# A change to a kernel

A Trainium2 kernel in raw Bass. Each change is traced through the code before it is run; then its result is given, and at the end why.

## The inputs

The reference program's inputs, by name, type and shape:

~~~text
x: float32 [8, 512, 288]
cond_1152: float32 [8, 288]
L0_cond_P: float32 [288, 64]
L0_cond_W: float32 [2016, 288]
L0_cond_b: float32 [2016]
L1_cond_w_adaln: float32 [288, 1728]
L1_cond_b_adaln: float32 [1728]
L1_cond_w_qkv: float32 [288, 864]
L1_cond_b_qkv: float32 [864]
L1_cond_w_proj: float32 [288, 288]
L1_cond_b_proj: float32 [288]
L1_cond_w_gate: float32 [288, 4]
L1_cond_w1: float32 [4, 288, 1152]
L1_cond_b1: float32 [4, 1152]
L1_cond_w2: float32 [4, 1152, 288]
L1_cond_b2: float32 [4, 288]
~~~

## The kernel

This version passes the check below. Parts that the changes do not touch are left out, as marked.

~~~python
from contextlib import ExitStack
import concourse.bass as bass
from concourse import mybir
F32 = mybir.dt.float32
F32R = mybir.dt.float32r
BF16 = mybir.dt.bfloat16
ALU = mybir.AluOpType
ACT = mybir.ActivationFunctionType
AX = mybir.AxisListType
NB, T, C = 8, 512, 288
NT = T // 128
D = 64
CH = 96
NCH = C // CH
NH = 16
HD = C // NH
# ... lines 17 to 23 left out
NE = 4
# ... lines 25 to 28 left out
VW = 20
# ... lines 30 to 38 left out
def build(nc, x, condT, P, WT, bU, w_adaln, b_adaln, w_qkv, b_qkv, w_proj, b_proj, w_gate, w1, b1T, w2, b2, out):
# ... lines 40 to 43 left out
    qk_d = nc.dram_tensor("qk_scratch", (2 * NH, NPART, HD, T), BF16).ap()
    xn_d = nc.dram_tensor("xn_scratch", (NB, 128, 5, T), F32).ap()
    with ExitStack() as ctx:
        def sb(name, shape, dt=F32, c=ctx):
            return c.enter_context(nc.sbuf_tensor(name, shape, dt))
        def sem(name):
            return ctx.enter_context(nc.semaphore(name))
        R = [ctx.enter_context(nc.psum_tensor(f"ringR{k}", [128, 512], F32)) for k in range(2)]
        ST = [ctx.enter_context(nc.psum_tensor(f"ringS{k}", [128, 2, 512], F32)) for k in range(2)]
        OB = [ctx.enter_context(nc.psum_tensor(f"bankO{k}", [128, 512], F32)) for k in range(2)]
        bank = [R[0][:], R[1][:], ST[0][:, 0], ST[0][:, 1], ST[1][:, 0], ST[1][:, 1], OB[0][:], OB[1][:]]
        ident = sb("ident", [128, 128])
# ... lines 56 to 60 left out
        ab = ctx.enter_context(ExitStack())
        wqh = sb("wqh", [128, 3, 3 * C], F32R, ab)
        wql = sb("wql", [128, 2, 3 * C], F32R, ab)
        wp = sb("wp", [CH, NCH, C], F32, ab)
        wgh = sb("wgh", [128, 3, NE], F32R, ab)
        wgl = sb("wgl", [128, 2, NE], F32R, ab)
        b2s = sb("b2s", [NE, C], F32, ab)
# ... lines 68 to 120 left out
        Qs = sb("Qs", [128, NH, T], BF16, ab)
        Ks = sb("Ks", [128, NH, T], BF16, ab)
        PT = sb("PT", [128, 2, NT, T], F32, ab)
        Va = sb("Va", [128, NT, NH, VW], F32, ab)
# ... lines 125 to 130 stand in the diff
        rstd = sb("rstd", [128, 2, NT], F32, ab)
        xh = sb("xh", [128, NT, XW], F32, ab)
        F = sb("F", [128, 3, T], F32, ab)
        Hh = sb("Hh", [128, 3, T], F32R, ab)
        Hl = sb("Hl", [128, 2, T], F32R, ab)
        Nh = sb("Nh", [128, 3, T], F32R, ab)
        Nl = sb("Nl", [128, 2, T], F32R, ab)
        QF = sb("QF", [128, 2, T], F32, ab)
        prt = sb("prt", [128, 2, NPART, T], BF16, ab)
        mx = sb("mx", [128, NT, NH // NT, NT], F32, ab)
# ... lines 141 to 149 stand in the diff
        modn = sb("modn", [128, 12], F32, ab)
        yt = sb("yt", [128, 2, C], F32, ab)
        lg = sb("lg", [128, NT, NE], F32, ab)
        k1 = sb("k1", [128, NT, NE], F32, ab)
        k2 = sb("k2", [128, NT, NE], F32, ab)
# ... lines 155 to 161 stand in the diff
        w1h = sb("w1h", [128, HT, 3, 128], F32R)
        w1l = sb("w1l", [128, HT, 2, 128], F32R)
        w2h = sb("w2h", [128, HT, C], F32R)
        w2l = sb("w2l", [128, HT, C], F32R)
        b1s = sb("b1s", [128, NE * HT])
        xn = sb("xn", [128, 2, 5, T], F32R)
        gc = sb("gc", [128, 2, C])
        GF = sb("GF", [128, 3, T])
        Gh = sb("Gh", [128, 3, T], F32R)
        Gl = sb("Gl", [128, 3, T], F32R)
# ... lines 172 to 174 left out
 lr_ready p_sq sq_ready rotm p_rot rot_ready rot_out
 qrE qrD sigma upd a0 V_ready XT_ready p_Y Y_ready p_X p_U U_ready
# ... lines 177 to 183 stand in the diff
        S = {n: sem(n) for n in names}
        qin = [sem(f"qk_in_quad{k}") for k in range(4)]
# ... lines 186 to 193 left out
        block = ctx.enter_context(nc.Block())
        def fixed(i, n):
# ... lines 196 to 201 stand in the diff
            return (R[0][:], R[1][:], OB[0][:], OB[1][:])[t]
        def wait_apart(engine, sem, value):
            engine.wait_ge(sem, value)
            engine.sem_inc(S["apart"], 1)
        def bc(ap, shape):
            return ap.to_broadcast(shape)
        @block.sync
        def _(sp):
# ... lines 210 to 230 left out
            sp.dma_start(wp[:], w_proj.rearrange("(t p) n -> p t n", p=CH)).then_inc(S["ld_misc"], 16)
            sp.dma_start(b2s[:], b2).then_inc(S["ld_misc"], 16)
            for m in range(MT):
                sp.dma_start(bqk[0:MROWS[m], m:m + 1],
                             b_qkv[m * HP * HD:m * HP * HD + MROWS[m]].rearrange("(p o) -> p o", o=1)).then_inc(S["ld_misc"], 16)
# ... lines 236 to 256 left out
            def load_front(i):
                if not (isinstance(i, int) and i == 0):
                    wait_apart(sp, S["xrot"], i * NT)
# ... lines 260 to 262 left out
                sp.dma_start(xin[:], x[i].rearrange("(t p) c -> p t c", p=128)).then_inc(S["ld_x"], 16)
                sp.dma_start(rot[:], rot_d[i]).then_inc(S["ld_rot"], 16)
# ... lines 265 to 271 stand in the diff
            def store_parts(i):
                for m in range(MT):
                    wait_apart(sp, S["qkl"], i * MT + m + 1)
                    n = MROWS[m] // HD
                    for p in range(NPART):
                        sp.dma_start(qk_d[m * HP:m * HP + n, p], prt[0:MROWS[m], m % 2, p, :]).then_inc(parts_out[m % 2], 16)
            def load_quad(i, q):
# ... lines 279 to 281 left out
                if not (isinstance(i, int) and i == 0):
                    wait_apart(sp, S["st_ps"], (i - 1) * 32 + 8 * q + 8)
                h = 4 * q
                for stack, base, groups in ((Ks, NH, ((0, 3, 0), (3, 2, 0), (5, 1, 0))), (Qs, 0, None)):
                    if groups:
                        for g, n, p in groups:
                            src = qk_d[base + h:base + h + 4, p:p + n].rearrange("h p d t -> (p d) h t")
                            sp.dma_start(stack[g * HD:(g + n) * HD, h:h + 4, :], src).then_inc(qin[q], 16)
                    else:
                        for g, p in enumerate((0, 0, 0, 1, 1, 2)):
                            src = qk_d[base + h:base + h + 4, p].rearrange("h d t -> d h t")
                            sp.dma_start(stack[g * HD:(g + 1) * HD, h:h + 4, :], src).then_inc(qin[q], 16)
            def load_max(i, q):
                wait_apart(sp, S["mT_sb"], i * 4 + q + 1)
                sp.dma_start(Qs[KROWS:KROWS + NPART, 4 * q:4 * q + 4, :], mTs[:, q % 2, :]).then_inc(m_in[q % 2], 16)
            def store_xn(i):
                sp.wait_ge(S["nHi"], i * 4 + 4)
                wait_apart(sp, S["nLo"], i * 2 + 2)
                sp.dma_start(xn_d[i, :, 0:2, :], Nh[:, 0:2, :].bitcast(F32)).then_inc(S["xn_out"], 16)
# ... lines 301 to 311 stand in the diff
                    load_quad(i, 2)
# ... lines 313 to 335 stand in the diff
            sp.dma_start(b1s[:], b1T).then_inc(S["ld_b1"], 16)
            def load_expert(e):
# ... lines 338 to 375 left out
        def _(pool):
# ... lines 377 to 417 left out
            pool.tensor_tensor(dg[:], bc(ident[0:NB, 0:NB].unsqueeze(2), [NB, NB, NSQ + 1]),
                               bc(fs[:].unsqueeze(1), [NB, NB, NSQ + 1]), ALU.mult).then_inc(S["expm_pool"], 1)
# ... lines 420 to 422 left out
            for t in range(NSQ):
# ... lines 424 to 432 left out
                pool.tensor_tensor(L[:], RR[:], bc(fsb[:, :, t:t + 1], [D, NB, D]), ALU.mult).then_inc(S["pch"], 1)
                pool.tensor_tensor(LT[:], RT[:], bc(fsb[:, :, t:t + 1], [D, NB, D]), ALU.mult).then_inc(S["pch"], 1)
# ... lines 435 to 440 left out
            pool.tensor_tensor(RT[:], RT[:], bc(ident[0:D, 0:D].unsqueeze(1), [D, NB, D]), ALU.subtract).then_inc(S["rotm"], 1)
# ... lines 442 to 444 left out
                pool.wait_ge(gate_out[k], 16 * NB // 2)
            pool.wait_ge(S["p_rot"], NB)
# ... lines 447 to 452 stand in the diff
                wait_apart(pool, chain_sem, i + 1)
                pool.tensor_tensor(rstd[:, k], ve[:, k], nhalf[:], ALU.pow).then_inc(out_sem, 1)
            def split_front(i):
                for c in range(3):
                    rows = 128 if c < 2 else STACK
                    wait_apart(pool, S["hF"], i * 3 + c + 1)
                    if c == 0 and not fixed(i, 0):
                        wait_apart(pool, S["v_ps"], i * NT)
# ... lines 461 to 464 left out
            def last_parts(i):
                for m in range(MT):
                    pool.wait_ge(S["qkm"], i * MT + m + 1)
                    pool.tensor_tensor(prt[0:MROWS[m], m % 2, 2, :], QF[0:MROWS[m], m % 2, :],
                                       prt[0:MROWS[m], m % 2, 1, :], ALU.subtract).then_inc(S["qkl"], 1)
            def split_tail(i):
                for c in range(3):
                    rows = 128 if c < 2 else STACK
                    wait_apart(pool, S["nF"], i * 3 + c + 1)
                    if c == 0 and not fixed(i, 0):
                        pool.wait_ge(S["xn_out"], i * 48)
                        wait_apart(pool, S["gl_ps"], i)
                    pool.tensor_copy(Nh[0:rows, c, :], F[0:rows, c, :]).then_inc(S["nHi"], 1)
# ... lines 478 to 498 stand in the diff
            eps_pow(NB - 1, 1, S["mvn"], S["rstd_n"], S["var_eps2"])
# ... lines 500 to 524 left out
        def _(act):
            act.wait_ge(S["ld_cond"], 16)
            act.activation(eT[:], cT[:], ACT.Exp, scale=-1.0).then_inc(S["e_silu"], 1)
            def side(k):
                if k == 2:
                    act.wait_ge(S["p_mods"], 1)
                    for s in range(4):
                        for c, rows in ((slice(0, 2), 128), (slice(2, 3), STACK)):
                            n = c.stop - c.start
                            src = bank[2][0:rows, s * 24 + c.start * 8:s * 24 + c.stop * 8].rearrange("p (c b) -> p c b", b=NB)
                            dst = modt[0:rows, :, 3 * s + c.start:3 * s + c.stop].rearrange("p b c -> p c b")
# ... lines 536 to 595 left out
            def z_out(i):
                act.wait_ge(S["z_ps"], i + 1)
                act.activation(zT[:], R[1][0:D, :], ACT.Copy).then_inc(S["z_sb"], 1)
            def hT_out(i, nosplit=False):
                act.wait_ge(S["ld_modf"], i * 16 + 16)
                for c in range(3):
                    rows = 128 if c < 2 else STACK
                    act.wait_ge(S["hT_ps"], i * 3 + c + 1)
                    if c == 0 and not fixed(i, 0):
                        act.wait_ge(S["hHi"], i * 4)
                        act.wait_ge(S["hLo"], i * 2)
                        if not fixed(i, 1):
                            act.wait_ge(S["nHi"], (i - 2) * 4)
                            act.wait_ge(S["nLo"], (i - 2) * 2)
                    act.activation(F[0:rows, c, :], R[c % 2][0:rows, :], ACT.Identity, scale=modf[0:rows, 3 + c:4 + c],
                                   bias=modf[0:rows, c:c + 1]).then_inc(S["hF"], 1)
            def qk_out(i):
                for m in range(MT):
                    rows = MROWS[m]
                    act.wait_ge(S["qk_ps"], i * MT + m + 1)
                    if m >= 2:
                        act.wait_ge(S["qkl"], i * MT + (m - 1))
                        act.wait_ge(parts_out[m % 2], parts_stored(i, m - 2))
                    elif not fixed(i, 0):
                        act.wait_ge(S["qkl"], i * MT)
                        act.wait_ge(parts_out[m % 2], parts_stored(i - 1, 4 - m % 2))
                    src = R[(m + 1) % 2][0:rows, :]
                    act.activation(QF[0:rows, m % 2, :], src, ACT.Identity, bias=bqk[0:rows, m:m + 1]).then_inc(S["qkF"], 1)
                    act.activation(prt[0:rows, m % 2, 0, :], src, ACT.Identity, bias=bqk[0:rows, m:m + 1])\
                        .then_inc(S["qkh"], 1)
            def mT_out(i, q):
                act.wait_ge(S["mT_ps"], i * 4 + q + 1)
                if q >= 2 or not fixed(i, 0):
                    act.wait_ge(m_in[q % 2], (i * 2 + q // 2) * 16)
                act.activation(mTs[:, q % 2, :], R[0][0:48, 0:64].bitcast(BF16), ACT.Copy).then_inc(S["mT_sb"], 1)
            def exps(i, h):
# ... lines 632 to 644 stand in the diff
                    rows = 128 if c < 2 else STACK
# ... lines 646 to 652 left out
                    act.activation(F[0:rows, c, :], R[c % 2][0:rows, :], ACT.Identity,
                                   scale=modn[0:rows, 9 + c:10 + c], bias=modn[0:rows, 6 + c:7 + c]).then_inc(S["nF"], 1)
            def gate_exp(i):
                act.wait_ge(S["top"], i + 1)
# ... lines 657 to 686 stand in the diff
            z_out(0)
# ... lines 688 to 699 stand in the diff
            cwT_out(NB - 1)
# ... lines 701 to 703 left out
            def gelus(e, g, later):
                for t in range(HT):
# ... lines 706 to 715 left out
                    act.activation(Gh[:, t % 3, :], GF[:, t % 3, :], ACT.Copy).then_inc(S["ghi"], 1)
# ... lines 717 to 723 left out
        def _(v):
# ... lines 725 to 810 left out
            link(v.reciprocal(dd[:, 1:2], dd[:, 0:1]))
            link(v.tensor_scalar(dd[:, 2:3], dd[:, 1:2], -2.0, None, ALU.mult))
            link(v.tensor_scalar(dd[:, 3:4], dd[:, 1:2], 2.0, None, ALU.mult))
            v.scalar_tensor_tensor(XX[:, 0, :], R[0][0:D, 0:D], dd[:, 2:3], striu[:], ALU.mult, ALU.mult)\
# ... lines 815 to 821 left out
            pu = bank[6][0:CH, 0:NCH * D].rearrange("p (t d) -> p t d", t=NCH)
            v.tensor_scalar(U[:, 1:NCH, :], pu[:, 1:NCH, :], -1.0, None, ALU.mult).then_inc(S["U_ready"], 1)
            v.scalar_tensor_tensor(U[:, 0, :], pu[:, 0, :], -1.0, ident[0:CH, 0:D], ALU.mult, ALU.add).then_inc(S["U_ready"], 1)
            v.tensor_scalar(UT[:, D:C], bank[7][0:D, D:C], -1.0, None, ALU.mult).then_inc(S["U_ready"], 1)
# ... lines 826 to 832 stand in the diff
                    v.wait_ge(S["delta_ps"], i * NT + t + 1)
                    v.tensor_tensor(X2[:, i, t, :], R[t % 2][:, 0:C], xin[:, t, :], ALU.add).then_inc(S["xrot"], 1)
                    wait_apart(v, S["xrot"], i * NT + t + 1)
                    v.bn_stats(st6[:, 0, t, :], X2[:, i, t, :]).then_inc(S["bst"], 1)
                for t in range(NT):
                    wait_apart(v, S["bst"], i * NT + t + 1)
                    v.bn_aggr(mv[:, 0, t, :], st6[:, 0, t, :]).then_inc(S["mvf"], 1)
            def normalise(i, k, ready, done):
                v.wait_ge(ready, i + 1)
                for t in range(NT):
# ... lines 843 to 845 left out
                    v.tensor_scalar(xh[:, t, 256:XW].rearrange("p (r n) -> p r n", r=3),
                                    bc(last.unsqueeze(1), [128, 3, 32]), mv[:, k, t, 0:1], rstd[:, k, t:t + 1],
                                    ALU.subtract, ALU.mult).then_inc(done, 1)
            def norm_front(i):
                if not fixed(i, 0):
                    v.wait_ge(S["hT_ps"], i * 3)
                    if not fixed(i, 1):
                        v.wait_ge(S["nT_ps"], (i - 2) * 3)
                normalise(i, 0, S["rstd_f"], S["xh_f1"])
            def h_lo(i):
                if not (isinstance(i, int) and i == 0):
                    v.wait_ge(S["v_ps"], i * NT)
# ... lines 858 to 860 left out
            def qk_parts(i):
                for m in range(MT):
                    rows, s = MROWS[m], m % 2
                    v.wait_ge(S["qkF"], i * MT + m + 1)
                    v.wait_ge(S["qkh"], i * MT + m + 1)
                    v.tensor_tensor(QF[0:rows, s, :], QF[0:rows, s, :], prt[0:rows, s, 0, :], ALU.subtract)\
                        .then_inc(S["qkr"], 1)
# ... lines 868 to 874 stand in the diff
                                    bv[:].rearrange("p (h d) -> p h d", h=NH), ALU.add).then_inc(S["v_sb"], 1)
            def maxima(i, h):
                q, s = h // 4, h % 4
                for t in range(NT):
                    v.wait_ge(S["s_ps"], i * 64 + (4 * h + t + 1))
                    v.tensor_reduce(mx[:, q, s, t:t + 1], R[t % 2][:], AX.X, ALU.max, negate=True).then_inc(S["smax"], 1)
            def max_parts(i, q):
                v.wait_ge(S["smax"], i * 64 + 16 * (q + 1))
                if q:
                    v.wait_ge(S["mT_ps"], i * 4 + q)
                else:
                    v.wait_ge(S["mT_ps"], i * 4)
                m = mx[:, q].rearrange("p h t -> p (h t)")
                first = i * 16 + 4 * q
                v.tensor_copy(mp[:, 0, :], m).then_inc(S["mparts"], 1)
                v.wait_ge(S["mparts"], first + 1)
                v.tensor_tensor(mr[:], m, mp[:, 0, :], ALU.subtract).then_inc(S["mparts"], 1)
                v.wait_ge(S["mparts"], first + 2)
# ... lines 893 to 908 stand in the diff
                    v.wait_ge(S["proj_ps"], i * NT + t + 1)
                    v.tensor_tensor(yt[:, t % 2, :], R[t % 2][:, 0:C], bp[:], ALU.add).then_inc(S["yg"], 1)
                    v.wait_ge(S["yg"], i * 8 + 2 * t + 1)
                    v.tensor_tensor(yt[:, t % 2, :], yt[:, t % 2, :], gat[:, 0, :], ALU.mult).then_inc(S["yg"], 1)
                    v.wait_ge(S["yg"], i * 8 + 2 * t + 2)
                    v.tensor_tensor(X2[:, i, t, :], X2[:, i, t, :], yt[:, t % 2, :], ALU.add).then_inc(S["x2_1"], 1)
                    wait_apart(v, S["x2_1"], i * NT + t + 1)
                    v.bn_stats(st6[:, 1, t, :], X2[:, i, t, :]).then_inc(S["bst2"], 1)
                for t in range(NT):
                    wait_apart(v, S["bst2"], i * NT + t + 1)
                    v.bn_aggr(mv[:, 1, t, :], st6[:, 1, t, :]).then_inc(S["mvn"], 1)
            def norm_tail(i):
                v.wait_ge(S["nT_ps"], i * 3)
                fronts = i + 3 if not isinstance(i, int) else min(i + 3, NB)
                v.wait_ge(S["hT_ps"], fronts * 3)
                normalise(i, 1, S["rstd_n"], S["xh_n"])
# ... lines 925 to 943 left out
            def top2(i):
                step, n = seq(i, NLG)
                v.wait_ge(S["gl_ps"], i + 1)
                step(v.tensor_copy(lg[:], R[0][:, 0:NT * NE].rearrange("p (t e) -> p t e", t=NT)))
                step(v.tensor_reduce(m12[:, 0, :], lg[:], AX.X, ALU.max))
                step(v.tensor_tensor(l2[:], lg[:], bc(m12[:, 0, :].unsqueeze(2), [128, NT, NE]), ALU.is_equal))
                first_of(step, k1, l2)
                step(v.scalar_tensor_tensor(l2[:], k1[:], -3.0e38, lg[:], ALU.mult, ALU.add))
                step(v.tensor_reduce(m12[:, 1, :], l2[:], AX.X, ALU.max))
                step(v.tensor_tensor(l2[:], l2[:], bc(m12[:, 1, :].unsqueeze(2), [128, NT, NE]), ALU.is_equal))
                first_of(step, k2, l2)
                v.tensor_tensor(m12[:, 2, :], m12[:, 1, :], m12[:, 0, :], ALU.subtract).then_inc(S["top"], 1)
                assert n[0] == NLG
            def weights(i):
                v.wait_ge(S["g_exp"], i + 1)
                w = S["cw_ready"]
                v.tensor_scalar(m12[:, 0, :], m12[:, 3, :], 1.0, None, ALU.add).then_inc(w, 1)
                v.wait_ge(w, i * 6 + 1)
                v.reciprocal(m12[:, 1, :], m12[:, 0, :]).then_inc(w, 1)
                v.wait_ge(w, i * 6 + 2)
                v.tensor_tensor(k2[:], k2[:], bc(m12[:, 3, :].unsqueeze(2), [128, NT, NE]), ALU.mult).then_inc(w, 1)
                v.wait_ge(w, i * 6 + 3)
                v.tensor_tensor(k1[:], k1[:], k2[:], ALU.add).then_inc(w, 1)
                v.wait_ge(w, i * 6 + 4)
                v.tensor_tensor(cw[:, i], k1[:], bc(m12[:, 1, :].unsqueeze(2), [128, NT, NE]), ALU.mult).then_inc(w, 1)
                v.tensor_tensor(lg[:], k1[:], bc(m12[:, 1, :].unsqueeze(2), [128, NT, NE]), ALU.mult).then_inc(w, 1)
            def b2_add(i):
                for t in range(NT):
                    v.wait_ge(S["b2_ps"], i * NT + t + 1)
# ... lines 973 to 1021 stand in the diff
            top2(NB - 1)
            weights(NB - 1)
            b2_add(NB - 1)
# ... lines 1025 to 1054 left out
        def _(pe):
            mm = pe.matmul
            def side(k):
                if k == 2:
                    pe.wait_ge(S["ld_wad"], 16 * 26)
                    pe.wait_ge(S["s_silu"], 3)
                    for s, sec in enumerate((0, 1, 3, 4)):
                        for c in range(3):
                            rows = 128 if c < 2 else STACK
                            dst = bank[2][0:rows, s * 24 + c * 8:s * 24 + c * 8 + 8]
# ... lines 1065 to 1198 left out
            def f_xT(i):
                pe.wait_ge(S["ld_x"], i * 16 + 16)
                transposed(i, xin, CH, S["xT_ps"], S["xT_sb"])
            def f_z(i):
                pe.wait_ge(S["xT_sb"], i * 3 + 3)
                r = ring(1, S["z_sb"], i + 1)
                for c in range(NCH):
                    last = mm(r[0:D, :], U[:, c, :], xT[:, c, :], start=(c == 0), stop=(c == NCH - 1))
                last.then_inc(S["z_ps"], 1)
            def f_delta(i):
                pe.wait_ge(S["z_sb"], i + 1)
                pe.wait_ge(S["ld_rot"], i * 16 + 16)
                for t in range(NT):
                    r = ring(t, S["xrot"], i * NT + t + 1)
                    mm(r[:, 0:C], zT[:, t * 128:(t + 1) * 128], rot[:], start=True, stop=True).then_inc(S["delta_ps"], 1)
            def f_hT(i):
                pe.wait_ge(S["xh_f1"], i * 8 + 8)
                transposed(i, xh, 128, S["hT_ps"], S["hF"])
            def f_qk(i):
                pe.wait_ge(S["hHi"], i * 4 + 4)
                pe.wait_ge(S["hLo"], i * 2 + 2)
                for m in range(MT):
# ... lines 1221 to 1223 left out
                    split_mm(r[0:rows, :],
                             (lambda c: wqh[0:128 if c < 2 else STACK, c, cols], lambda c: wql[:, c, cols]),
                             (lambda c: Hh[0:128 if c < 2 else STACK, c, :], lambda c: Hl[:, c, :]), 512)\
                        .then_inc(S["qk_ps"], 1)
            def m_v(i):
                for t in range(NT):
                    tok = slice(t * 128, (t + 1) * 128)
                    r = ring(t, S["v_sb"], i * NT + t + 1)
                    split_mm(r[:, 0:C],
                             (lambda c: Hh[0:128 if c < 2 else STACK, c, tok], lambda c: Hl[:, c, tok]),
                             (lambda c: wqh[0:128 if c < 2 else STACK, c, 2 * C:3 * C], lambda c: wql[:, c, 2 * C:3 * C]), C)\
                        .then_inc(S["v_ps"], 1)
            def m_scores(i, h, t):
                r = ring(t, S["smax"], i * 64 + (4 * h + t + 1))
                mm(r[:], Qs[0:KROWS, h, t * 128:(t + 1) * 128], Ks[0:KROWS, h, :], start=True, stop=True)\
                    .then_inc(S["s_ps"], 1)
            def m_shifted(i, h, k):
                if h % 4 == 0 and k == 0:
                    pe.wait_ge(m_in[h // 4 % 2], (i * 2 + (h // 8 + 1)) * 16)
                if h or not fixed(i, 0):
                    pe.wait_ge(S["expd"], i * 32 + (2 * h - 1 + k))
                for n in range(2):
                    kt = 2 * k + n
# ... lines 1247 to 1266 stand in the diff
                pe.sem_inc(S["apart"], 1)
# ... lines 1268 to 1281 stand in the diff
                transposed(i, xh, 128, S["nT_ps"], S["nF"])
            def t_gate(i):
                pe.wait_ge(S["nHi"], i * 4 + 4)
                pe.wait_ge(S["nLo"], i * 2 + 2)
                r = ring(0, S["lgc"], i * 20 + 1)
                for t in range(NT):
                    tok = slice(t * 128, (t + 1) * 128)
                    last = split_mm(r[:, t * NE:(t + 1) * NE],
                                    (lambda c: Nh[0:128 if c < 2 else STACK, c, tok], lambda c: Nl[:, c, tok]),
                                    (lambda c: wgh[0:128 if c < 2 else STACK, c, :], lambda c: wgl[:, c, :]), NE)
                last.then_inc(S["gl_ps"], 1)
            def t_cwT(i):
                pe.wait_ge(S["cw_ready"], i * 6 + 6)
                r = ring(0, S["cwT_sb"], i + 1)
                for t in range(NT):
                    last = pe.transpose(r[0:NE, t * 128:(t + 1) * 128], lg[:, t, :], ident[:])
                last.then_inc(S["cwT_ps"], 1)
            def t_b2(i):
# ... lines 1300 to 1351 stand in the diff
            f_z(0)
            f_delta(0)
            f_hT(0)
# ... lines 1355 to 1371 stand in the diff
            t_gate(NB - 1)
            t_cwT(NB - 1)
            t_b2(NB - 1)
            pe.wait_ge(S["x2_2"], NB * NT)
            def group(e, pair, u, later):
# ... lines 1377 to 1386 left out
                def combine(t):
# ... lines 1388 to 1390 left out
                    for m in range(NT):
                        tok = slice(m * 128, (m + 1) * 128)
                        dst = m2_bank(m)[:, 0:C]
# ... lines 1394 to 1435 left out
~~~

## The check

Each version is built for the chip and then run in the instruction-level simulator with its race detector on. The run must end, and the outputs must be finite and agree with the reference within bounds. A version can fail by a data race, a semaphore race, a deadlock, NaN or inf, wrong values, a read of memory that it has not written, or a refusal by the build. The simulator fills memory that was never written with NaN and refuses most reads of bytes that still belong to an earlier tile.

## Change 1, to the kernel above

~~~diff
--- before.py
+++ after.py
@@ -125,6 +125,7 @@
         xin = sb("xin", [128, NT, C], F32, ab)
         xT = sb("xT", [CH, NCH, T], F32, ab)
         zT = sb("zT", [D, T], F32, ab)
+        oTh = sb("oTh", [VW, T], F32, ab)
         st6 = sb("st6", [128, 2, NT, 6], F32, ab)
         mv = sb("mv", [128, 2, NT, 2], F32, ab)
         ve = sb("ve", [128, 2, NT], F32, ab)
@@ -141,9 +142,8 @@
         mr = sb("mr", [128, 16], F32, ab)
         mp = sb("mp", [128, NPART, 16], BF16, ab)
         mTs = sb("mTs", [48, 2, 128], BF16, ab)
-        rec = sb("rec", [128, 2, NT, NT], F32, ab)
+        rec = sb("rec", [128, 2, NT, 2], F32, ab)
         o = sb("o", [128, NT, C], F32, ab)
-        oT = sb("oT", [CH, NCH, T], F32, ab)
         gat = sb("gat", [128, 2, C], F32, ab)
         rot = sb("rot", [D, C], F32, ab)
         modf = sb("modf", [128, 12], F32, ab)
@@ -155,7 +155,6 @@
         us = sb("us", [128, NT, NE], F32, ab)
         l2 = sb("l2", [128, NT, NE], F32, ab)
         m12 = sb("m12", [128, 4, NT], F32, ab)
-        cwT = sb("cwT", [NE, T], F32, ab)
         ab.close()
         wr = sb("wr", [128, HT, 3, 128], F32)
         vr = sb("vr", [128, HT, C], F32)
@@ -177,7 +176,7 @@
  wq_split dch pch
  kones vones ld_x ld_rot ld_modf ld_modn ld_gat
  xT_ps xT_sb z_ps z_sb delta_ps xrot bst mvf var_eps rstd_f xh_f1 hT_ps hF hHi hLo
- qk_ps qkF qkh qkr qkm qkl v_ps v_sb s_ps smax mparts mT_ps mT_sb st_ps expd av_ps orec o_sb oT_ps oT_sb proj_ps yg x2_1
+ qk_ps qkF qkh qkr qkm qkl v_ps v_sb s_ps smax mparts mT_ps mT_sb st_ps expd av_ps avT tok_ps orec o_sb oT_ps oT_sb proj_ps yg x2_1
  bst2 mvn var_eps2 rstd_n xh_n nT_ps nF nHi nLo xn_out
  gl_ps lgc top g_exp cw_ready cwT_ps cwT_sb b2_ps b2g x2_2
  ld_b1 w_free w_hi w_lo m1_ps gelu ghi glo m2_ps eg acc apart""".split()
@@ -196,6 +195,7 @@
             return isinstance(i, int) and i == n
         def parts_stored(i, m):
             return (i * (3 - m % 2) + (m // 2 + 1)) * NPART * 16
+        tok = OB[1][:, 0:NT * 2 * VW].rearrange("p (t s d) -> p t s d", t=NT, s=2)
         def m1_bank(t):
             return (ST[0][:, 0, :], ST[0][:, 1, :], ST[1][:, 0, :])[t % 3]
         def m2_bank(t):
@@ -265,7 +265,7 @@
                 sp.dma_start(modf[:], mod_d[i]).then_inc(S["ld_modf"], 16)
             def load_tail(i):
                 if not (isinstance(i, int) and i == 0):
-                    sp.wait_ge(S["nF"], i * 3)
+                    wait_apart(sp, S["nF"], i * 3)
                     wait_apart(sp, S["b2g"], i * NT)
                 sp.dma_start(modn[:], mod_d[i]).then_inc(S["ld_modn"], 16)
                 sp.dma_start(gat[:], gate_d[i].partition_broadcast(128)).then_inc(S["ld_gat"], 16)
@@ -301,11 +301,10 @@
                 sp.dma_start(xn_d[i, :, 2:4, :], Nl[:].bitcast(F32)).then_inc(S["xn_out"], 16)
                 sp.dma_start(xn_d[i, 0:STACK, 4, :], Nh[0:STACK, 2, :].bitcast(F32)).then_inc(S["xn_out"], 16)
             load_front(0)
-            load_tail(0)
             store_parts(0)
             for q in range(4):
                 load_quad(0, q)
-            def sequence(i, first=False, last=False):
+            def sequence(i, first=False, second=False, last=False):
                 if not last:
                     load_front(i + 1)
                 if not first:
@@ -313,23 +312,23 @@
                 load_max(i, 0)
                 if not first:
                     load_quad(i, 3)
+                    load_tail(i - 1)
                 load_max(i, 1)
                 load_max(i, 2)
                 if not last:
                     store_parts(i + 1)
                     load_quad(i + 1, 0)
-                if not first:
-                    store_xn(i - 1)
                 load_max(i, 3)
                 if not last:
                     load_quad(i + 1, 1)
                 if not first:
-                    load_tail(i)
+                    store_xn(i - 1)
             sequence(0, first=True)
-            sequence(1)
+            sequence(1, second=True)
             with sp.Fori(2, NB - 1) as i:
                 sequence(i)
             sequence(NB - 1, last=True)
+            load_tail(NB - 1)
             store_xn(NB - 1)
             sp.wait_ge(S["xn_out"], NB * 48)
             sp.wait_ge(S["x2_2"], NB * NT)
@@ -447,6 +446,8 @@
             pool.memset(Ks[96:128], 1.0).then_inc(S["kones"], 1)
             pool.wait_ge(S["kones"], 1)
             pool.memset(Va[:, :, :, HD:HD + 1], 1.0).then_inc(S["vones"], 1)
+            pool.wait_ge(S["vones"], 1)
+            pool.memset(Va[:, :, :, HD + 1:VW], 0.0).then_inc(S["vones"], 1)
             def eps_pow(i, k, mean_sem, out_sem, chain_sem):
                 wait_apart(pool, mean_sem, i * NT + NT)
                 pool.tensor_scalar(ve[:, k], mv[:, k, :, 1], 1.0, 1e-6, ALU.mult, ALU.add).then_inc(chain_sem, 1)
@@ -478,21 +479,19 @@
                 pool.wait_ge(S["nHi"], i * 4 + 3)
                 pool.tensor_tensor(Nh[32:64, 2, :], F[32:64, 2, :], Nh[32:64, 2, :].bitcast(F32), ALU.subtract)\
                     .then_inc(S["nHi"], 1)
-            def sequence(i, first=False, last=False):
+            def sequence(i, first=False, second=False, last=False):
                 if not last:
                     eps_pow(i + 1, 0, S["mvf"], S["rstd_f"], S["var_eps"])
-                if not first:
-                    eps_pow(i - 1, 1, S["mvn"], S["rstd_n"], S["var_eps2"])
-                if not last:
                     split_front(i + 1)
                     last_parts(i + 1)
                 if not first:
+                    eps_pow(i - 1, 1, S["mvn"], S["rstd_n"], S["var_eps2"])
                     split_tail(i - 1)
             eps_pow(0, 0, S["mvf"], S["rstd_f"], S["var_eps"])
             split_front(0)
             last_parts(0)
             sequence(0, first=True)
-            sequence(1)
+            sequence(1, second=True)
             with pool.Fori(2, NB - 1) as i:
                 sequence(i)
             sequence(NB - 1, last=True)
@@ -632,13 +631,18 @@
                 for k in range(2):
                     act.wait_ge(S["st_ps"], i * 32 + (2 * h + k + 1))
                     if h >= 2 or not fixed(i, 0):
-                        act.wait_ge(S["av_ps"], i * NH + (h - 1))
+                        act.wait_ge(S["av_ps"], i * 32 + (2 * (h - 2) + k + 1))
                     act.activation(PT[:, h % 2, 2 * k:2 * k + 2, :], ST[k][:], ACT.Exp, scale=SCALE)\
                         .then_inc(S["expd"], 1)
+            def av_out(i, h):
+                act.wait_ge(S["av_ps"], i * 32 + (2 * h + 2))
+                if h or not fixed(i, 0):
+                    act.wait_ge(S["tok_ps"], i * NH + h)
+                act.activation(oTh[:], OB[0][0:VW, :], ACT.Copy).then_inc(S["avT"], 1)
             def oT_out(i):
                 for c in range(NCH):
                     act.wait_ge(S["oT_ps"], i * 3 + c + 1)
-                    act.activation(oT[:, c, :], R[c % 2][0:CH, :], ACT.Copy).then_inc(S["oT_sb"], 1)
+                    act.activation(xT[:, c, :], R[c % 2][0:CH, :], ACT.Copy).then_inc(S["oT_sb"], 1)
             def nT_out(i):
                 act.wait_ge(S["ld_modn"], i * 16 + 16)
                 for c in range(3):
@@ -657,30 +661,34 @@
                 act.activation(m12[:, 3, :], m12[:, 2, :], ACT.Exp).then_inc(S["g_exp"], 1)
             def cwT_out(i):
                 act.wait_ge(S["cwT_ps"], i + 1)
-                act.activation(cwT[:], R[0][0:NE, :], ACT.Copy).then_inc(S["cwT_sb"], 1)
-            def sequence(i, first=False, last=False):
+                act.activation(zT[0:NE, :], R[0][0:NE, :], ACT.Copy).then_inc(S["cwT_sb"], 1)
+            def sequence(i, first=False, second=False, last=False):
                 for h in range(NH):
-                    if h == 15 and not first:
-                        cwT_out(i - 1)
+                    if h == 4 and not (first or second):
+                        cwT_out(i - 2)
                     if h < 8 and not first:
                         exps(i - 1, h + 8)
                     if h >= 8:
                         exps(i, h - 8)
+                    if h >= 10:
+                        av_out(i, h - 10)
+                    elif not first:
+                        av_out(i - 1, h + 6)
+                    if h == 2 and not (first or second):
+                        gate_exp(i - 2)
                     if h == 8 and not last:
                         xT_out(i + 1)
-                    if h == 9:
+                    if h == 9 and not last:
+                        z_out(i + 1)
+                    if h == 11:
+                        if not last:
+                            hT_out(i + 1)
                         if not first:
                             oT_out(i - 1)
-                        if not last:
-                            z_out(i + 1)
-                    if h == 11 and not last:
-                        hT_out(i + 1)
                     if h == 12 and not last:
                         qk_out(i + 1)
-                    if h == 13 and not first:
+                    if h == 15 and not first:
                         nT_out(i - 1)
-                    if h == 14 and not first:
-                        gate_exp(i - 1)
                     if h % 4 == 3:
                         mT_out(i, h // 4)
             xT_out(0)
@@ -688,12 +696,18 @@
             hT_out(0)
             qk_out(0)
             sequence(0, first=True)
-            sequence(1)
+            sequence(1, second=True)
             with act.Fori(2, NB - 1) as i:
                 sequence(i)
             sequence(NB - 1, last=True)
-            for h in range(8, NH):
-                exps(NB - 1, h)
+            for h in range(8, NH + 2):
+                if h == 12:
+                    cwT_out(NB - 2)
+                if h < NH:
+                    exps(NB - 1, h)
+                av_out(NB - 1, h - 2)
+                if h == 10:
+                    gate_exp(NB - 2)
             oT_out(NB - 1)
             nT_out(NB - 1)
             gate_exp(NB - 1)
@@ -826,7 +840,7 @@
             v.scalar_tensor_tensor(UT[:, 0:D], bank[7][0:D, 0:D], -1.0, ident[0:D, 0:D], ALU.mult, ALU.add)\
                 .then_inc(S["U_ready"], 1)
             v.wait_ge(S["rot_out"], 16)
-            v.wait_ge(S["vones"], 1)
+            v.wait_ge(S["vones"], 2)
             def xrot(i):
                 v.wait_ge(S["ld_x"], i * 16 + 16)
                 for t in range(NT):
@@ -868,7 +882,7 @@
                     v.wait_ge(S["qkr"], i * MT + m + 1)
                     v.tensor_copy(prt[0:rows, s, 1, :], QF[0:rows, s, :]).then_inc(S["qkm"], 1)
             def v_out(i):
-                v.wait_ge(S["av_ps"], i * NH)
+                v.wait_ge(S["av_ps"], i * 32)
                 for t in range(NT):
                     v.wait_ge(S["v_ps"], i * NT + t + 1)
                     v.tensor_tensor(Va[:, t, :, 0:HD], R[t % 2][:, 0:C].rearrange("p (h d) -> p h d", h=NH),
@@ -893,16 +907,16 @@
                 v.tensor_copy(mp[:, 1, :], mr[:]).then_inc(S["mparts"], 1)
                 v.wait_ge(S["mparts"], first + 3)
                 v.tensor_tensor(mp[:, 2, :], mr[:], mp[:, 1, :], ALU.subtract).then_inc(S["mparts"], 1)
-            def o_out(i, q):
-                v.wait_ge(S["av_ps"], i * NH + 4 * q + 4)
-                src = OB[q % 2][:, 0:4 * NT * VW].rearrange("p (h t d) -> p h t d", h=4, t=NT)
-                v.reciprocal(rec[:, q % 2], src[:, :, :, HD]).then_inc(S["orec"], 1)
-                v.wait_ge(S["orec"], i * 4 + q + 1)
-                if q == 0:
+            def o_out(i, p):
+                v.wait_ge(S["tok_ps"], i * NH + 2 * p + 2)
+                src = tok
+                v.reciprocal(rec[:, p % 2], src[:, :, :, HD]).then_inc(S["orec"], 1)
+                v.wait_ge(S["orec"], i * 8 + p + 1)
+                if p == 0:
                     v.wait_ge(S["oT_ps"], i * 3)
-                for s in range(4):
-                    v.tensor_tensor(o[:, :, (4 * q + s) * HD:(4 * q + s + 1) * HD], src[:, s, :, 0:HD],
-                                    bc(rec[:, q % 2, s, :].unsqueeze(2), [128, NT, HD]), ALU.mult).then_inc(S["o_sb"], 1)
+                v.tensor_tensor(o[:, :, 2 * p * HD:2 * (p + 1) * HD].rearrange("p t (s d) -> p t s d", s=2),
+                                src[:, :, :, 0:HD], bc(rec[:, p % 2].unsqueeze(3), [128, NT, 2, HD]), ALU.mult)\
+                    .then_inc(S["o_sb"], 1)
             def x2_attn(i):
                 v.wait_ge(S["ld_gat"], i * 16 + 16)
                 for t in range(NT):
@@ -973,49 +987,50 @@
                     v.tensor_tensor(yt[:, t % 2, :], R[(t + 1) % 2][:, 0:C], gat[:, 1, :], ALU.mult).then_inc(S["b2g"], 1)
                     v.wait_ge(S["b2g"], i * NT + t + 1)
                     v.tensor_tensor(X2[:, i, t, :], X2[:, i, t, :], yt[:, t % 2, :], ALU.add).then_inc(S["x2_2"], 1)
-            def sequence(i, first=False, last=False):
+            def sequence(i, first=False, second=False, last=False):
                 for h in range(NH):
-                    if h == 15 and not first:
-                        b2_add(i - 1)
+                    if h == 4 and not (first or second):
+                        b2_add(i - 2)
                     maxima(i, h)
                     if h % 4 == 3:
                         max_parts(i, h // 4)
-                    if h == 12:
-                        o_out(i, 0)
-                    if h in (0, 4, 8) and not first:
-                        o_out(i - 1, h // 4 + 1)
+                    if h in (12, 14):
+                        o_out(i, (h - 12) // 2)
+                    if h % 2 == 0 and h <= 10 and not first:
+                        o_out(i - 1, h // 2 + 2)
+                    if h == 2 and not (first or second):
+                        top2(i - 2)
+                        weights(i - 2)
                     if h == 8:
                         v_out(i)
-                    if h == 10:
-                        if not last:
-                            xrot(i + 1)
-                        if not first:
-                            x2_attn(i - 1)
-                        if not last:
-                            norm_front(i + 1)
+                    if h == 10 and not last:
+                        xrot(i + 1)
+                        norm_front(i + 1)
                     if h == 11 and not last:
                         h_lo(i + 1)
-                    if h == 12:
-                        if not last:
-                            qk_parts(i + 1)
-                        if not first:
-                            norm_tail(i - 1)
+                    if h == 12 and not last:
+                        qk_parts(i + 1)
                     if h == 13 and not first:
+                        x2_attn(i - 1)
+                    if h == 14 and not first:
+                        norm_tail(i - 1)
+                    if h == 15 and not first:
                         n_lo(i - 1)
-                    if h == 14 and not first:
-                        top2(i - 1)
-                        weights(i - 1)
             xrot(0)
             norm_front(0)
             h_lo(0)
             qk_parts(0)
             sequence(0, first=True)
-            sequence(1)
+            sequence(1, second=True)
             with v.Fori(2, NB - 1) as i:
                 sequence(i)
             sequence(NB - 1, last=True)
-            for q in range(1, 4):
-                o_out(NB - 1, q)
+            for p in range(2, 8):
+                o_out(NB - 1, p)
+                if p == 3:
+                    top2(NB - 2)
+                    weights(NB - 2)
+                    b2_add(NB - 2)
             x2_attn(NB - 1)
             norm_tail(NB - 1)
             n_lo(NB - 1)
@@ -1247,20 +1262,23 @@
                     last = mm(ST[k][:, n, :], Ks[0:KROWS + NPART, h, kt * 128:(kt + 1) * 128], Qs[0:KROWS + NPART, h, :],
                               start=True, stop=True)
                 last.then_inc(S["st_ps"], 1)
-            def m_av(i, h):
-                q, s = h // 4, h % 4
-                if h == 0:
+            def m_av(i, h, k):
+                if h == 0 and k == 0:
                     pe.wait_ge(S["v_sb"], i * NT + NT)
-                if s == 0:
-                    if q >= 2 or not fixed(i, 0):
-                        pe.wait_ge(S["o_sb"], i * 16 + (q - 1) * 4)
-                pe.wait_ge(S["expd"], i * 32 + (2 * h + 2))
-                for t in range(NT):
-                    dst = OB[q % 2][:, (s * NT + t) * VW:(s * NT + t) * VW + HD + 1]
-                    for kt in range(NT):
-                        last = mm(dst, PT[:, h % 2, kt, t * 128:(t + 1) * 128], Va[:, kt, h, 0:HD + 1],
-                                  start=(kt == 0), stop=(kt == NT - 1))
+                if k == 0 and (h or not fixed(i, 0)):
+                    pe.wait_ge(S["avT"], i * NH + h)
+                pe.wait_ge(S["expd"], i * 32 + (2 * h + k + 1))
+                for kt in (2 * k, 2 * k + 1):
+                    last = mm(OB[0][0:VW, :], Va[:, kt, h, :], PT[:, h % 2, kt, :], start=(kt == 0), stop=(kt == NT - 1))
                 last.then_inc(S["av_ps"], 1)
+            def m_tok(i, h):
+                p = h // 2
+                if h % 2 == 0 and (p or not fixed(i, 0)):
+                    pe.wait_ge(S["o_sb"], i * 8 + p)
+                wait_apart(pe, S["avT"], i * NH + (h + 1))
+                for t in range(NT):
+                    last = pe.transpose(tok[:, t, h % 2, :], oTh[:, t * 128:(t + 1) * 128], ident[0:VW, 0:VW])
+                last.then_inc(S["tok_ps"], 1)
             def m_mT(i, q):
                 pe.wait_ge(S["mparts"], i * 16 + 4 * q + 4)
                 r = ring(0, S["mT_sb"], i * 4 + q + 1)
@@ -1268,14 +1286,14 @@
                 pe.transpose(r[0:48, 0:64].bitcast(BF16), mp[:].rearrange("p k n -> p (k n)"), identb[:])\
                     .then_inc(S["mT_ps"], 1)
             def t_oT(i):
-                pe.wait_ge(S["o_sb"], i * 16 + 16)
+                pe.wait_ge(S["o_sb"], i * 8 + 8)
                 transposed(i, o, CH, S["oT_ps"], S["oT_sb"])
             def t_proj(i):
                 pe.wait_ge(S["oT_sb"], i * 3 + 3)
                 for t in range(NT):
                     r = ring(t, S["yg"], i * 8 + 2 * t + 1)
                     for c in range(NCH):
-                        last = mm(r[:, 0:C], oT[:, c, t * 128:(t + 1) * 128], wp[:, c, :], start=(c == 0), stop=(c == NCH - 1))
+                        last = mm(r[:, 0:C], xT[:, c, t * 128:(t + 1) * 128], wp[:, c, :], start=(c == 0), stop=(c == NCH - 1))
                     last.then_inc(S["proj_ps"], 1)
             def t_nT(i):
                 pe.wait_ge(S["xh_n"], i * 8 + 8)
@@ -1300,52 +1318,52 @@
                 pe.wait_ge(S["cwT_sb"], i + 1)
                 for t in range(NT):
                     r = ring(t + 1, S["b2g"], i * NT + t + 1)
-                    mm(r[:, 0:C], cwT[:, t * 128:(t + 1) * 128], b2s[:], start=True, stop=True).then_inc(S["b2_ps"], 1)
-            def sequence(i, first=False, last=False):
+                    mm(r[:, 0:C], zT[0:NE, t * 128:(t + 1) * 128], b2s[:], start=True, stop=True).then_inc(S["b2_ps"], 1)
+            def sequence(i, first=False, second=False, last=False):
                 for h in range(NH):
-                    if h < 8:
-                        st = None if first else (i - 1, h + 8)
-                        av = None if first else (i - 1, h + 7)
-                    else:
-                        st = (i, h - 8)
-                        av = (i, h - 9) if h > 8 else (None if first else (i - 1, NH - 1))
+                    def behind(n):
+                        return (i, h - n) if h >= n else None if first else (i - 1, h - n + NH)
+                    st, av, tk = behind(8), behind(10), behind(11)
                     if h % 4 == 0:
                         pe.wait_ge(qin[h // 4], (i + 1) * 144)
-                    if h == 15 and not first:
-                        t_cwT(i - 1)
-                        t_b2(i - 1)
+                    if h == 4 and not (first or second):
+                        t_cwT(i - 2)
+                        t_b2(i - 2)
                     m_scores(i, h, 0)
                     m_scores(i, h, 1)
+                    if tk:
+                        m_tok(*tk)
+                    if av:
+                        m_av(*av, 0)
                     if st:
                         m_shifted(*st, 0)
                     m_scores(i, h, 2)
+                    if av:
+                        m_av(*av, 1)
+                    m_scores(i, h, 3)
                     if st:
                         m_shifted(*st, 1)
-                    m_scores(i, h, 3)
-                    if av:
-                        m_av(*av)
+                    if h == 2 and not (first or second):
+                        t_gate(i - 2)
                     if h == 8:
                         m_v(i)
                         if not last:
                             f_xT(i + 1)
-                    if h == 9:
+                    if h == 9 and not last:
+                        f_z(i + 1)
+                    if h == 10 and not last:
+                        f_delta(i + 1)
+                    if h == 11:
+                        if not last:
+                            f_hT(i + 1)
                         if not first:
                             t_oT(i - 1)
-                        if not last:
-                            f_z(i + 1)
-                    if h == 10:
-                        if not last:
-                            f_delta(i + 1)
-                        if not first:
-                            t_proj(i - 1)
-                    if h == 11 and not last:
-                        f_hT(i + 1)
                     if h == 12 and not last:
                         f_qk(i + 1)
                     if h == 13 and not first:
+                        t_proj(i - 1)
+                    if h == 15 and not first:
                         t_nT(i - 1)
-                    if h == 14 and not first:
-                        t_gate(i - 1)
                     if h % 4 == 3:
                         m_mT(i, h // 4)
             f_xT(0)
@@ -1355,17 +1373,28 @@
             f_qk(0)
             pe.wait_ge(S["kones"], 1)
             sequence(0, first=True)
-            sequence(1)
+            sequence(1, second=True)
             with pe.Fori(2, NB - 1) as i:
                 read[:] = [(S["mT_sb"], i * 4), (S["smax"], i * 64)]
                 sequence(i)
             read[:] = [(S["mT_sb"], (NB - 1) * 4), (S["smax"], (NB - 1) * 64)]
             sequence(NB - 1, last=True)
-            for h in range(8, NH):
-                m_shifted(NB - 1, h, 0)
-                m_shifted(NB - 1, h, 1)
-                m_av(NB - 1, h - 1)
-            m_av(NB - 1, NH - 1)
+            for h in range(8, NH + 3):
+                if h == 12:
+                    t_cwT(NB - 2)
+                    t_b2(NB - 2)
+                if h - 3 < NH:
+                    m_tok(NB - 1, h - 3)
+                if h - 2 < NH:
+                    m_av(NB - 1, h - 2, 0)
+                if h < NH:
+                    m_shifted(NB - 1, h, 0)
+                if h - 2 < NH:
+                    m_av(NB - 1, h - 2, 1)
+                if h < NH:
+                    m_shifted(NB - 1, h, 1)
+                if h == 10:
+                    t_gate(NB - 2)
             t_oT(NB - 1)
             t_proj(NB - 1)
             t_nT(NB - 1)
~~~

### Trace

1. Hunks in order.
 - Buffers: `oTh` [20, 512] F32 is added. `rec` shrinks to [128,2,NT,2]. `oT` and `cwT` are removed.
 - Semaphores: `avT` and `tok_ps` are added.
 - `tok`: a view of the first 160 columns of OB[1].
 - Sync: `load_tail` is delayed by one batch and now uses wait_apart. `store_xn` moves to the end of the sequence.
 - Pool: the columns HD+1..VW of `Va` are zeroed (`vones` reaches 2). `eps_pow(i-1,1)` moves after `last_parts(i+1)`.
 - Scalar: `exps` waits on `av_ps` counted per half head (32 per batch). `av_out` is new. `oT_out` writes `xT` and `cwT_out` writes `zT[0:NE]`. `gate_exp` and `cwT_out` lag two batches.
 - Vector: `v_out` waits for `av_ps` i*32. `o_out` works on eight head pairs. `x2_attn`, `norm_tail`, `n_lo`, `top2`, `weights` and `b2_add` move.
 - Tensor: `m_av(i,h,k)` writes OB[0][0:20]. `m_tok` transposes into OB[1]. `av` lags scores by ten heads and `tok` by eleven. The tail work moves. `read` resets are unchanged.
 - The closing loops are rewritten.

2. Space and operands. `oT` (3*512*4 = 6144 bytes per partition), `cwT` (2048) and part of `rec` go. `oTh` costs 2048, so SBUF use falls. `mm(OB[0][0:VW, :], Va[:, kt, h, :], PT[:, h % 2, kt, :])` has K=128, M=20, N=512, exactly one 2 KiB bank. The transpose input is `oTh[:, 128 cols]` of 20 partitions with `ident[0:VW, 0:VW]`, output [128, 20]; the shapes agree. Columns 18 and 19 of `Va` are now read. They are written by `pool.memset(Va[:, :, :, HD + 1:VW], 0.0)`, and Vector passes `v.wait_ge(S["vones"], 2)` before any `v_out`, whose `v_sb` gates `m_av`. No unwritten read there.

3. Is OB[0] safe between heads? `m_av` with k=0 waits `avT` i*NH+h, so head h starts after h heads have been copied. `av_out` waits `av_ps` i*32+2h+2, both halves. `oTh` has one slot: `act.wait_ge(S["tok_ps"], i * NH + h)` makes head h's copy wait for the transposes of head h-1. Ordered.

4. Is OB[1] read while Tensor writes it? `m_tok` at an even head waits `o_sb` i*8+p; `o_out(i,p)` waits `tok_ps` i*NH+2p+2. For p=2: head 4 needs `o_sb` 2, heads 4 and 5 bring `tok_ps` to 6, and then Vector reads. The second head of a pair is written before Vector's wait can pass. No collision.

5. Does `PT` get overwritten early? `exps(i,h)` half k waits `av_ps` i*32+2(h-2)+k+1. Head 2 half 0 needs 1, half 1 needs 2. In iteration 10 Tensor issues `av(i,0,0)` before `shifted(i,2,0)`, and `av(i,0,1)` before `shifted(i,2,1)`. The waits are met in the order issued.

6. Shared `xT`: `xT_out(i+1)` at h=8, `z_out(i+1)` at h=9 waits `z_ps` (so `f_z` has read `xT`), `oT_out(i-1)` at h=11. `t_proj(i-1)` reads it at h=13, ahead of the next batch's `f_xT`. The Trainium skill's TensorE page says matmuls start and complete in program order, so a later `xT_ps` covers the projection. Shared `zT`: `cwT_out(i-2)` at h=4 waits `cwT_ps`, issued after the earlier `f_delta`; `z_out` at h=9 waits `z_ps`, issued after `t_b2`. Both reuses hold.

7. Does the unchanged reset `read[:] = [(S["mT_sb"], i * 4), (S["smax"], i * 64)]` miss a reader, as `t_nT` at h=15 now follows `scores(i,15,3)` in R[1]? `nT_out` precedes `mT_out(i,3)` on Scalar, a strict FIFO, and the next R[0] score waits that `mT_sb`. The R[1] reader is covered.

8. `Va` reuse. `v_out(i)` has `v.wait_ge(S["av_ps"], i * 32)`: all 16 heads of batch i-1 must be multiplied. In which Tensor iteration is the last one? `behind(10)` gives for h<10 the pair (i-1, h+6). At h=8 that is head 14, and at h=9 head 15. In the kernel before the change, h=8 had `(i - 1, NH - 1)`, head 15. The lag has grown, yet `if h == 8: v_out(i)` and `if h == 8: m_v(i)` remain where they were.

9. Sequence 0: `v_out(0)` waits 0 and passes. `m_av(0,h)` runs for h=0..5 in iterations 10..15, so `av_ps` = 12 at the end.

10. Sequence 1, Tensor: iteration 0 issues head 6 and iteration 8 issues head 14. After `av(0,14,1)` `av_ps` = 30. At the end of iteration 8 comes `m_v(1)`: t=0 into R[0], t=1 into R[1], t=2 into R[0] again. The call `ring(t, S["v_sb"], i * NT + t + 1)` registers `v_sb` as reader; the body of `ring` is left out, but its `read` list holds one (semaphore, value) per R bank. So t=2 waits `v_sb` >= 5, the read of tile 0.

11. Sequence 1, Vector: iteration 8 does `maxima(1,8)`, `o_out(0,6)` (needs `tok_ps` 14, head 13, issued by Tensor in iteration 8), then `v_out(1)`: waits `av_ps` >= 32. It stands at 30. The increments 31 and 32 come from `av(0,15,0)` and `av(0,15,1)` in Tensor's iteration 9, behind all of `m_v(1)`. `v_sb` stays 4, as its only increment is in the loop behind the wait.

12. Can another engine free either side? `av_ps` is incremented only by `m_av`, `v_sb` only by `v_out`. Scalar in iteration 8 does `exps(1,0)` and `av_out(0,14)`, then stops in `xT_out(2)` for `xT_ps`, which Tensor issues after `m_v`. Sync and Pool increment neither. The cycle is Vector on `av_ps` 32, Tensor on `v_sb` 5.

13. Remaining places. `load_tail(i-1)` follows `load_quad(i,3)` (`st_ps` of iteration 7) and `b2_add(i-2)` at h=4; `x2_attn(i-1)` at h=13 comes after it. `t_gate(i-2)`, `top2`, `gate_exp` and `weights` all sit at h=2 and meet, and `cwT`/`b2` at h=4 likewise. Pool's `eps_pow(i-1,1)` waits `mvn` from h=13, after the `qkm` of h=12. None stops the run sooner.

14. Weighing: steps 8 to 12 give a circular wait on every schedule, first met in sequence 1 at h=8, with no earlier race or build fault found. The one unseen part is the `ring` body, whose calls show a wait on the bank's previous reader. The forecast is a hang in batch 1.

Verdict before the run: it deadlocks (chance of passing: 3 in 100).

### Result

The version deadlocked.

~~~text
DeadlockException: Deadlock detected!
simulate(): machine quiescent with 36 timeline(s) still parked — deadlock:
  core 0 I-10363: parked on SemWait { wait: SyncWait { sync_type: semaphore, id: 173, ant_name: Some("v_sb"), wait_mode: sem_ge_imm, wait_value: Some(5), wait_reg: None }, receive_overhead_ns: 29 }
  core 0 I-1494: parked on SemWait { wait: SyncWait { sync_type: semaphore, id: 158, ant_name: Some("mvf"), wait_mode: sem_ge_imm, wait_value: Some(12), wait_reg: None }, receive_overhead_ns: 8 }
  core 0 I-2571: parked on SemWait { wait: SyncWait { sync_type: semaphore, id: 151, ant_name: Some("xT_ps"), wait_mode: sem_ge_imm, wait_
~~~

## Trying a fix

Steps 8 to 12 already found this fault. I-10363, parked on `v_sb` for 5, is Tensor in `m_v(1)`; `mvf` 12 and the cut `xT_ps` wait follow. Both calls must move to iteration 9, behind head 15's `m_av`, before `m_av(i, 0, 0)` in iteration 10.

~~~diff
--- before.py
+++ after.py
@@ -1002,5 +1002,5 @@
                         top2(i - 2)
                         weights(i - 2)
-                    if h == 8:
+                    if h == 9:
                         v_out(i)
                     if h == 10 and not last:
@@ -1346,10 +1346,10 @@
                     if h == 2 and not (first or second):
                         t_gate(i - 2)
-                    if h == 8:
+                    if h == 8 and not last:
+                        f_xT(i + 1)
+                    if h == 9:
                         m_v(i)
                         if not last:
-                            f_xT(i + 1)
-                    if h == 9 and not last:
-                        f_z(i + 1)
+                            f_z(i + 1)
                     if h == 10 and not last:
                         f_delta(i + 1)
~~~

In iteration 9 Tensor issues both halves of head 15 before `m_v(i)`, so `av_ps` reaches i*32 and `v_out(i)` can feed `v_sb`; iteration 10 then finds `Va` ready. `f_z` follows `m_v` in R[1], and `v_out` needs nothing from `z_out`. `v_ps` still precedes `h_lo` and the split. The risk is a later fault that the hang hid, in the moved tail, the closing loops or a left-out wait. The printed orders agree, so a pass is likely. Chance of passing: 82 in 100.

The patched version passed the check.

The pass confirms that the cycle was the fault, and the check met no second one behind it; it was not run on a chip. The patch cures it, giving up the iteration between the V work and `m_av(i, 0, 0)`. "Both calls must move" is too strong: by trace, issuing both halves of head 15's `m_av` at the end of iteration 8, directly ahead of `m_v(i)`, instead of in iteration 9 would also do. No run tested either hunk alone.

## Why change 1 failed

The deciding rule comes from the code: each of two in-order streams waits for an increment placed behind the other's wait. Before the change, `m_av` of `(i - 1, NH - 1)` stood ahead of `m_v` in the same iteration, which protected the unchanged placement. A chip would hang too: the Trainium skill's page on debugging hangs lists unsatisfiable semaphore waits among the usual causes.

The trace in hindsight. The forecast of a hang was right, and steps 8 to 12 decided it; their counts hold.

Step 2 is false in "Columns 18 and 19 of `Va` are now read. They are written by `pool.memset(Va[:, :, :, HD + 1:VW], 0.0)`". With HD = 18 and VW = 20 that memset writes column 19 only. Column 18 is written by the 1.0 memset and was already read through `0:HD + 1`. The conclusion that nothing unwritten is read stands.

Steps 10 and 14 rested on the left-out body of `ring`; the parked wait on `v_sb` settles that doubt for the bank in question. Step 14 is false in calling that body "The one unseen part": step 12 also rests on the body of `xT_out`, which is left out too, and the parked wait on `xT_ps` agrees with it.

By trace, the patched version needs both of its moves. With `v_out` alone at h=9, `maxima(1, 9)` needs scores behind the stalled `m_v(1)`. With `m_v` alone, the third score of head 9 waits for a maximum behind the stalled `v_out(1)`, and the second half of head 15 comes after that score.

To carry over. When a change lengthens the lag of a producer in a hand-scheduled pipeline, recount in which iteration each of its increments is issued, and compare that with every wait that counts them and with the work queued before them.
